# A change to a kernel

A Trainium2 kernel in Tile for eight cores. Each change is traced through the code before it is run; then its result is given, and at the end why.

## The inputs

From the reference program:

~~~python
kernel_name = 'mk_prb_d1_jaxref_r8_c1e1c4'
~~~

The reference program's inputs, by name, type and shape, before any split over the cores:

~~~text
L0_attn_x: bfloat16 [4, 512, 128]
L0_attn_Wq: bfloat16 [128, 128]
L0_attn_Wk: bfloat16 [128, 128]
L0_attn_Wv: bfloat16 [128, 128]
L0_attn_Wo: bfloat16 [128, 128]
L0_attn_W_down_kv: bfloat16 [128, 32]
L0_attn_W_up_k: bfloat16 [32, 128]
L0_attn_W_up_v: bfloat16 [32, 128]
L0_ffn_Wr: bfloat16 [8, 128]
L0_ffn_br: bfloat16 [8]
L0_ffn_W1: bfloat16 [8, 512, 128]
L0_ffn_b1: bfloat16 [8, 512]
L0_ffn_W2: bfloat16 [8, 128, 512]
L0_ffn_b2: bfloat16 [8, 128]
L0_ffn_ln_w: bfloat16 [128]
L0_ffn_ln_b: bfloat16 [128]
~~~

## The kernel

This version passes the check below.

~~~python
import numpy as np
import ml_dtypes
import concourse.bass as bass
import concourse.tile as tile
from concourse import mybir
from concourse.libnrt import PhysicalAddress
from concourse.replica_groups import get_dma_mask_from_physical
from concourse.libnrt import logical_to_physical_core_id
F32 = mybir.dt.float32
BF16 = mybir.dt.bfloat16
ALU = mybir.AluOpType
ACTF = mybir.ActivationFunctionType
C_DECAY = 0.01 * 0.01
NH = 16
E = 8
def input_shard_spec():
    return {"L0_attn_x": (("core_a", "core_b"), None, None)}
def _tables():
    u = np.arange(256)
    c = C_DECAY
    pos = np.exp(c * u)
    neg = np.exp(-c * u)
    rows = np.concatenate([pos, neg])[None, :].astype(np.float32)
    scale = 1.0 / (np.sqrt(np.float32(128.0)) + 1e-8)
    p = np.arange(128)
    cst = np.zeros((128, 260), np.float32)
    for t in (0, 1):
        v = 128 * t + p
        f = pos if t == 0 else neg
        d = np.exp(-c * np.abs(v[:, None] - v[None, :]))
        cst[:, 128 * t:128 * t + 128] = d / (f[v][:, None] * f[v][None, :])
    for q in range(128):
        cst[q, 256 + (q % 32) // 8] = scale
    return rows, cst
def kernel(tc, ins, outs):
    nc = tc.nc
    out = outs[0]
    rows_np, cst_np = _tables()
    rows_d = nc.inline_tensor(rows_np)
    cst_d = nc.inline_tensor(cst_np)
    id_d = nc.inline_tensor(np.eye(128).astype(ml_dtypes.bfloat16))
    ET = mybir.EngineType
    with (
        tc.sbuf_pool(name="c", bufs=1) as cp,
        tc.sbuf_pool(name="w", bufs=2) as wp,
        tc.psum_pool(name="big", bufs=3) as pbig,
        tc.psum_pool(name="sm", bufs=2) as psm,
        tc.manual_schedule(engines={ET.PE, ET.DVE, ET.Activation, ET.Pool, ET.SP}),
    ):
        def S(shape, dt, name):
            return cp.tile(shape, dt, name=name)
        def PF(name):
            return psm.tile([128, 512], F32, name=name, tag="sm")
        def PB(name):
            return psm.tile([128, 512], BF16, name=name, tag="sm")
        V, A, G, T, Y = nc.vector, nc.scalar, nc.gpsimd, nc.tensor, nc.sync
        x_bf = S([128, 4, 128], BF16, "x_bf")
        dec = S([128, 512], F32, "dec")
        ident = S([128, 128], BF16, "ident")
        cst = S([128, 260], F32, "cst")
        diag = cst[:, 0:256]
        mask4 = cst[:, 256:260]
        wr = S([8, 128], BF16, "wr")
        W1T = [S([128, 1, 512 * n], BF16, "W1T%d" % i) for i, n in enumerate((2, 3, 3))]
        W1I = [(0, 0), (0, 1), (1, 0), (1, 1), (1, 2), (2, 0), (2, 1), (2, 2)]
        W2T = [S([128, 4, 512], BF16, "W2Ta"), S([128, 4, 512], BF16, "W2Tb")]
        b1 = S([128, 128], BF16, "b1")
        wqkv = S([128, 4, 128], BF16, "wqkv")
        wd = S([128, 32], BF16, "wd")
        wu = S([32, 256], BF16, "wu")
        br = S([128, 8], BF16, "br")
        lnw = S([128, 128], BF16, "lnw")
        lnb = S([128, 128], BF16, "lnb")
        b2 = S([128, 128], BF16, "b2")
        zb = S([128, 512], BF16, "zb")
        ones = S([128, 128], BF16, "ones")
        mhalf = S([128, 4], F32, "mhalf")
        eps = S([128, 1], F32, "eps")
        junk = S([128, 1], F32, "junk")
        vA = S([128, 4, NH, 9], BF16, "vA")
        gat = S([128, 8, 2, 128], BF16, "gat")
        w1v = ins["L0_ffn_W1"].rearrange("e f h -> (e f) h")
        w2v = ins["L0_ffn_W2"].rearrange("e h f -> (e h) f")
        def row(nm, n):
            return ins[nm].rearrange("(o e) -> o e", o=1).to_broadcast([128, n])
        V.memset(eps[:], 1e-5)
        V.memset(zb[:], 0.0)
        V.memset(b2[:], 0.0)
        Y.dma_start(out=x_bf[:].rearrange("p (t s) d -> p t s d", t=2), in_=ins["L0_attn_x"][0].rearrange("(t p s) d -> p t s d", t=2, s=2))
        b1v = ins["L0_ffn_b1"].rearrange("e (c f) -> (e c) f", f=128)
        Y.dma_start(out=b1[64:96, :], in_=b1v)
        Y.dma_start(out=W1T[0][:], in_=w1v[0:1024, :], transpose=True)
        Y.dma_start(out=W1T[1][:], in_=w1v[1024:2560, :], transpose=True)
        A.dma_start(out=ident[:], in_=id_d[:, :])
        A.activation(junk[:], eps[:], ACTF.Sqrt)
        A.dma_start(out=b1[96:128, :], in_=b1v)
        A.dma_start(out=wqkv[:, 1, :], in_=ins["L0_attn_Wk"][:, :])
        A.dma_start(out=wqkv[:, 2, :], in_=ins["L0_attn_Wv"][:, :])
        for g in range(2):
            G.dma_start(out=b1[32 * g:32 * g + 32, :], in_=b1v)
        G.dma_start(out=wr[:], in_=ins["L0_ffn_Wr"][:, :])
        G.dma_start(out=wd[:], in_=ins["L0_attn_W_down_kv"][:, :])
        G.dma_start(out=wu[:, 0:128], in_=ins["L0_attn_W_up_k"][:, :])
        G.dma_start(out=wu[:, 128:256], in_=ins["L0_attn_W_up_v"][:, :])
        G.memset(ones[:], 1.0)
        G.memset(mhalf[:], -0.5)
        G.dma_start(out=br[:], in_=row("L0_ffn_br", 8))
        G.dma_start(out=cst[:], in_=cst_d[:, :])
        G.memset(vA[:], 1.0)
        hv = V.snap(V.partition_id() % 2)
        Y.dma_start(out=wqkv[:, 0, :], in_=ins["L0_attn_Wq"][:, :])
        Y.dma_start(out=dec[:], in_=rows_d[0:1, :].to_broadcast([128, 512]))
        Y.dma_start(out=W1T[2][:], in_=w1v[2560:4096, :], transpose=True)
        Y.dma_start(out=W2T[0][:], in_=w2v[0:512, :], transpose=True)
        Y.dma_start(out=W2T[1][:], in_=w2v[512:1024, :], transpose=True)
        def own(hr, t):
            return x_bf[:, bass.ds(hr * 2 + t, 1), :]
        def oth(hr, t):
            return x_bf[:, bass.ds((1 - hr) * 2 + t, 1), :]
        wps = pbig.tile([128, 1024], F32, name="wps", tag="big")
        for i in range(8):
            T.matmul(wps[:, 0:512], zb[:, 0:128], zb[:], start=True, stop=True)
        st = S([128, 4, 6], F32, "st")
        mv = S([128, 4, 2], F32, "mv")
        ve = S([128, 4], F32, "ve")
        rstd = S([128, 4], F32, "rstd")
        xn = S([128, 4, 128], BF16, "xn")
        xnT = S([128, 512], BF16, "xnT")
        for t in range(2):
            V.bn_stats(st[:, t:t + 1, :], own(hv, t))
        for t in range(2):
            V.bn_aggr(mv[:, t, :], st[:, t, :])
        A.activation(ve[:, 0:2], mv[:, 0:2, 1], ACTF.Sqrt, bias=eps[:])
        V.reciprocal(rstd[:, 0:2], ve[:, 0:2])
        for t in range(2):
            V.tensor_scalar(xn[:, t:t + 1, :], own(hv, t), mv[:, t, 0:1], rstd[:, t:t + 1], ALU.subtract, ALU.mult)
        xo = S([128, 2, 128], BF16, "xo")
        gT = S([128, E, 4, 256], BF16, "gT")
        hps = {}
        def up_tile(e):
            hps[e] = pbig.tile([128, 4, 256], F32, name="hp", tag="big")
        def up_bias(e, first):
            for k in range(2):
                for m in range(2):
                    g = 32 * (2 * k + m)
                    r = g + (e + k) * 4 + 2 * m
                    st_ = first or k == 1
                    T.matmul(hps[e + k][:, 2 * m:2 * m + 2, :], b1[g:g + 32, :], ident[g:g + 32, r:r + 2].unsqueeze(2).to_broadcast([32, 2, 256]), start=st_, stop=not st_)
        def up_mm(e, first):
            for c in range(4):
                wi, wj = W1I[e]
                f0 = wj * 512 + c * 128
                T.matmul(hps[e][:, c, :], W1T[wi][:, 0, f0:f0 + 128], xnT[:, 0:256], start=(first and c % 2 == 0), stop=(not first and c % 2 == 1))
        def gelu(e):
            A.activation(gT[:, e, :, :], hps[e][:], ACTF.Gelu)
        psn = PB("ps_n")
        for t in range(2):
            T.transpose(psn[:, t * 128:(t + 1) * 128], xn[:, t, :], ident[:])
        V.tensor_copy(xnT[:, 0:256], psn[:, 0:256])
        up_tile(0)
        up_tile(1)
        up_bias(0, True)
        up_mm(0, False)
        up_mm(1, False)
        gelu(0)
        gelu(1)
        V.tensor_copy(xo[:], x_bf[:, bass.ds(hv * 2, 2), :])
        for t in range(2):
            V.bn_stats(st[:, 2 + t:3 + t, :], oth(hv, t))
        for t in range(2):
            V.bn_aggr(mv[:, 2 + t, :], st[:, 2 + t, :])
        V.tensor_scalar_add(ve[:, 2:4], mv[:, 2:4, 1], 1e-5)
        G.tensor_tensor(rstd[:, 2:4], ve[:, 2:4], mhalf[:, 0:2], ALU.pow)
        xnN = S([128, 512], BF16, "xnN")
        def natcopy(t):
            G.tensor_copy(xnN[:, 256 * t:256 * t + 256].rearrange("k (p s) -> k s p", s=2), xnT[:, 256 * t:256 * t + 256].rearrange("k (s p) -> k s p", s=2))
        natcopy(0)
        G.dma_start(out=b2[0:8, :], in_=ins["L0_ffn_b2"][:, :])
        G.dma_start(out=lnb[:], in_=row("L0_ffn_ln_b", 128))
        G.dma_start(out=lnw[:], in_=row("L0_ffn_ln_w", 128))
        G.dma_start(out=wqkv[:, 3, :], in_=ins["L0_attn_Wo"][:, :])
        wrT = S([128, 8], BF16, "wrT")
        xT = S([128, 256], BF16, "xT")
        psx = PB("ps_x")
        T.transpose(psx[:, 256:264], wr[:], ident[0:8, 0:8])
        for t in range(2):
            T.transpose(psx[:, t * 128:(t + 1) * 128], xo[:, t, :], ident[:])
        sT = S([128, 128], BF16, "sT")
        aT = S([32, 128], BF16, "aT")
        mkv = S([128, 256], BF16, "mkv")
        pss = PF("ps_s")
        T.matmul(pss[:, 0:128], wqkv[:, 1, :], ident[:], start=True, stop=False)
        T.matmul(pss[:, 0:128], wqkv[:, 2, :], ident[:], start=False, stop=True)
        V.tensor_copy(wrT[:], psx[:, 256:264])
        V.tensor_copy(xT[:], psx[:, 0:256])
        V.tensor_copy(sT[:], pss[:, 0:128])
        up_tile(2)
        up_mm(2, True)
        for t in range(2):
            V.tensor_scalar(xn[:, 2 + t:3 + t, :], oth(hv, t), mv[:, 2 + t, 0:1], rstd[:, 2 + t:3 + t], ALU.subtract, ALU.mult)
        Sm = S([128, 8], F32, "Sm")
        lg = S([128, 2, 8], F32, "lg")
        lt = S([128, 2, 8], F32, "lt")
        mx = S([128, 2, 8], F32, "mx")
        dd = S([128, 2], F32, "dd")
        th = S([128, 2], F32, "th")
        w2 = S([128, 2], F32, "w2")
        cw = S([128, 8, 2], F32, "cw")
        up_tile(3)
        up_bias(2, False)
        psa = PF("ps_a")
        T.matmul(psa[0:32, 0:128], wd[:], sT[:], start=True, stop=True)
        V.tensor_copy(aT[:], psa[0:32, 0:128])
        rps = PF("rps")
        T.matmul(rps[:, 0:8], ones[:], wrT[:], start=True, stop=True)
        for a in range(2):
            T.matmul(rps[:, 8 + a * 8:16 + a * 8], xT[:, a * 128:(a + 1) * 128], wrT[:], start=True, stop=True)
        V.tensor_copy(Sm[:], rps[:, 0:8])
        for a in range(2):
            V.scalar_tensor_tensor(lt[:, a, :], Sm[:], mv[:, a, 0:1], rps[:, 8 + a * 8:16 + a * 8], ALU.mult, ALU.subtract, reverse1=True)
        for a in range(2):
            V.scalar_tensor_tensor(lg[:, a, :], lt[:, a, :], rstd[:, a:a + 1], br[:], ALU.mult, ALU.add)
        gelu(2)
        up_mm(3, False)
        gelu(3)
        pst = PB("ps_t")
        for t in range(2):
            T.transpose(pst[:, t * 128:(t + 1) * 128], xn[:, 2 + t, :], ident[:])
        V.tensor_copy(xnT[:, 256:512], pst[:, 0:256])
        natcopy(1)
        psm_ = PF("ps_m")
        T.matmul(psm_[:, 0:256], aT[:], wu[:], start=True, stop=True)
        V.tensor_copy(mkv[:], psm_[:, 0:256])
        up_tile(4)
        up_mm(4, True)
        for a in range(2):
            V.max(mx[:, a, :], lg[:, a, :])
        V.tensor_sub(dd[:], mx[:, :, 0], mx[:, :, 1])
        qsb = S([128, 2, 256], BF16, "qsb")
        qm = S([128, 2, 4, 256], BF16, "qm")
        up_tile(5)
        up_bias(4, False)
        gelu(4)
        qps = PF("qps")
        T.matmul(qps[:, 0:256], wqkv[:, 0, :], xnT[:, 0:256], start=True, stop=True)
        dself = dec[:].rearrange("p (b u) -> p b u", b=4)[:, 0::3, :]
        def nat(ap):
            return ap.rearrange("k (b p s) -> k b s p", b=2, s=2)
        def perm(ap):
            return ap.rearrange("k (s b p) -> k b s p", s=2, b=2)
        dsf = dec[:].rearrange("k (b p s) -> k b s p", b=4, s=2)[:, 0::3, :, :]
        for b in range(2):
            V.tensor_tensor(nat(qsb[:, 0, :])[:, b], perm(qps[:, 0:256])[:, b], dsf[:, b], ALU.mult)
        V.tensor_tensor(qsb[:, 1, :].rearrange("k (p s) -> k s p", s=2), qps[:, 0:256].rearrange("k (s p) -> k s p", s=2), dec[:, bass.ds(hv * 256, 256)].rearrange("k (p s) -> k s p", s=2), ALU.mult)
        up_mm(5, False)
        kT = S([128, 512], BF16, "kT")
        kps = PF("kps")
        T.matmul(kps[:], mkv[:, 0:128], xnT[:], start=True, stop=True)
        for b in range(2):
            V.tensor_tensor(nat(kT[:, 0:256])[:, b], perm(kps[:, 0:256])[:, b], dsf[:, b], ALU.mult)
        V.scalar_tensor_tensor(kT[:, 256:512].rearrange("k (p s) -> k s p", s=2), kps[:, 256:512].rearrange("k (s p) -> k s p", s=2), float(np.exp(-C_DECAY * 256.0)), dec[:, bass.ds((1 - hv) * 256, 256)].rearrange("k (p s) -> k s p", s=2), ALU.mult, ALU.mult)
        gelu(5)
        up_tile(6)
        up_mm(6, True)
        for j in range(4):
            V.tensor_scalar(qm[:, :, j, :], qsb[:], mask4[:, j:j + 1], None, ALU.mult)
        up_tile(7)
        up_bias(6, False)
        gelu(6)
        up_mm(7, False)
        A.activation(th[:], dd[:], ACTF.Tanh, scale=0.5)
        gelu(7)
        vps = PF("vps")
        for t in range(4):
            T.matmul(vps[:, t * 128:(t + 1) * 128], xnN[:, t * 128:(t + 1) * 128], mkv[:, 128:256], start=True, stop=True)
        V.tensor_copy(vA[:, :, :, 0:8], vps[:].rearrange("p (t h d) -> p t h d", t=4, h=NH))
        V.tensor_scalar(w2[:], th[:], -0.5, 0.5, ALU.mult, ALU.add)
        for a in range(2):
            V.tensor_scalar(lt[:, a, :], lg[:, a, :], mx[:, a, 1:2], w2[:, a:a + 1], ALU.is_ge, ALU.mult)
            V.tensor_scalar(cw[:, :, a], lg[:, a, :], mx[:, a, 0:1], th[:, a:a + 1], ALU.is_ge, ALU.mult)
        V.tensor_add(cw[:], cw[:], lt[:].rearrange("p a e -> p e a"))
        acc = S([128, 2, 128], F32, "acc")
        xnf = S([128, 2, 128], F32, "xnf")
        xlb = S([128, 2, 128], F32, "xlb")
        for a in range(2):
            G.tensor_scalar(xnf[:, a:a + 1, :], xo[:, a:a + 1, :], mv[:, a, 0:1], rstd[:, a:a + 1], ALU.subtract, ALU.mult)
        for a in range(2):
            G.tensor_tensor(xlb[:, a:a + 1, :], xo[:, a:a + 1, :], lnb[:].unsqueeze(1), ALU.add)
        G.memset(gat[:], 0.0)
        base = S([128, 2, 128], F32, "base")
        fin = S([128, 2, 128], BF16, "fin")
        oT = S([128, 256], BF16, "oT")
        G.memset(oT[:], 0.0)
        yps, tmps = {}, {}
        def moe_down(e):
            if e % 2 == 0:
                yps[e // 2] = psm.tile([128, 4, 128], F32, name="yp", tag="sm")
            yp = yps[e // 2]
            for a in range(2):
                T.matmul(yp[:, (e % 2) * 2 + a, :], ident[:, e:e + 1].to_broadcast([128, 128]), b2[:], start=True, stop=False)
                for c in range(4):
                    T.matmul(yp[:, (e % 2) * 2 + a, :], gT[:, e, c, a * 128:(a + 1) * 128], W2T[e // 4][:, c, (e % 4) * 128:(e % 4 + 1) * 128], start=False, stop=(c == 3))
        def moe_add(k, first=False):
            tmp = wp.tile([128, 4, 128], F32, name="tmp", tag="tmp")
            V.tensor_tensor(tmp[:], yps[k][:], cw[:, 2 * k:2 * k + 2, :].rearrange("p e a -> p (e a)").unsqueeze(2).to_broadcast([128, 4, 128]), ALU.mult)
            for q in range(2):
                G.tensor_tensor(acc[:], xnf[:] if first and q == 0 else acc[:], tmp[:, 2 * q:2 * q + 2, :], ALU.add)
        st2 = S([128, 2, 6], F32, "st2")
        mv2 = S([128, 2, 2], F32, "mv2")
        ve2 = S([128, 2], F32, "ve2")
        rs2 = S([128, 2], F32, "rs2")
        def moe_stats():
            for a in range(2):
                V.bn_stats(st2[:, a, :], acc[:, a, :])
            for a in range(2):
                V.bn_aggr(mv2[:, a, :], st2[:, a, :])
            V.tensor_scalar_add(ve2[:], mv2[:, :, 1], 1e-12)
            G.tensor_tensor(rs2[:], ve2[:], mhalf[:, 0:2], ALU.pow)
        def moe_last(k):
            for q in range(2):
                for t in range(2):
                    V.scalar_tensor_tensor(acc[:, t, :], yps[k][:, 2 * q + t, :], cw[:, 2 * k + q, t:t + 1], acc[:, t, :], ALU.mult, ALU.add)
        def moe_base():
            for t in range(2):
                V.scalar_tensor_tensor(base[:, t, :], acc[:, t, :], mv2[:, t, 0:1], lnw[:], ALU.subtract, ALU.mult)
            for t in range(2):
                V.scalar_tensor_tensor(base[:, t, :], base[:, t, :], rs2[:, t:t + 1], xlb[:, t, :], ALU.mult, ALU.add)
        tiles = []
        for a in range(2):
            n = [(a, 2, 0), (a, 2, 1), (a, 3, 0), (a, 3, 1), (a, 1 - a, 0), (a, 1 - a, 1)]
            d = [(a, a, 0), (a, a, 1)]
            tiles += [n[0], n[1], n[2], n[3], d[0], n[4], d[1], n[5]] if a == 0 else [n[0], n[1], d[0], n[2], n[3], n[4], d[1], n[5]]
        NT = len(tiles)
        sps, exs, ops = {}, {}, {}
        def scores(i):
            a, kt, gp = tiles[i]
            var = 1 if kt >= 2 else 0
            sp = pbig.tile([128, 2, 4, 128], F32, name="sp", tag="big")
            sps[i] = sp
            for gg in range(2):
                g = gp * 2 + gg
                T.matmul(sp[:, gg, :, :], kT[32 * g:32 * g + 32, kt * 128:(kt + 1) * 128], qm[32 * g:32 * g + 32, var, :, a * 128:(a + 1) * 128], start=True, stop=True)
            if kt == a:
                V.tensor_tensor(sp[:].rearrange("p g j u -> p (g j) u"), sp[:].rearrange("p g j u -> p (g j) u"), diag[:, a * 128:(a + 1) * 128].unsqueeze(1).to_broadcast([128, 8, 128]), ALU.mult)
        def expo(i):
            ex = wp.tile([128, 8, 128], BF16, name="ex", tag="ex", bufs=4)
            exs[i] = ex
            A.activation(ex[:], sps[i][:].rearrange("p g j u -> p (g j) u"), ACTF.Exp)
        def av(i):
            a, kt, gp = tiles[i]
            if i % 8 == 0:
                ops[a] = PF("op")
            for hh in range(8):
                head = gp * 8 + hh
                T.matmul(ops[a][:, head * 9:head * 9 + 9], exs[i][:, hh, :], vA[:, kt, head, :], start=(i % 8 == 0 and hh == 0), stop=(i % 8 == 7 and hh == 7))
        ons = {}
        def fin1(a):
            ons[a] = wp.tile([128, NH, 8], BF16, name="on", tag="on")
            ov = ops[a][:, 0:144].rearrange("p (h d) -> p h d", d=9)
            rc = wp.tile([128, NH, 1], F32, name="rc", tag="rc")
            V.reciprocal(rc[:], ov[:, :, 8:9])
            V.tensor_tensor(ons[a][:], ov[:, :, 0:8], rc[:].to_broadcast([128, NH, 8]), ALU.mult)
        def fin2(a):
            ps = PB("ps_ot")
            T.transpose(ps[:, 0:128], ons[a][:].rearrange("p h d -> p (h d)"), ident[:])
            V.tensor_copy(oT[:, a * 128:(a + 1) * 128], ps[:, 0:128])
        def fin3(a):
            ps = psm.tile([128, 4, 128], F32, name="ps_f", tag="sm")
            p0 = 64 * a
            for t in range(2):
                T.matmul(ps[:, t, :], oT[:, t:256:2], wqkv[:, 3, :], start=True, stop=True)
            V.tensor_add(fin[p0:p0 + 64, :, :], ps[p0:p0 + 64, 0:2, :], base[p0:p0 + 64, :, :])
        outv = out.rearrange("b s d -> (b s) d").rearrange("(r p t) d -> p r t d", r=8, t=2)
        def gather(cc, a):
            recv = cc.sems[a]
            p0 = 64 * a
            for arm in tc.SwitchCoreId([ET.Pool]):
                rank = arm.logical % 8
                dst = arm.logical - rank
                me = arm.pa.phys
                dphys = logical_to_physical_core_id(dst, arm.node_id_4)
                dpa = PhysicalAddress.from_phys(dphys, node_id=arm.node_id_4)
                mask = get_dma_mask_from_physical(me, dphys)
                cc.remote_dma(gat[p0:p0 + 64, rank, :, :], fin[p0:p0 + 64, :, :], remote_sem=recv, pid=dpa.pnc, routing_id=dpa.rid, dma_engine_mask=mask)
                if rank == 0:
                    tot = 0
                    for r in range(8):
                        tot += bin(get_dma_mask_from_physical(logical_to_physical_core_id(dst + r, arm.node_id_4), dphys)).count("1")
                    cc.wait_inc(recv, tot, acquire=[gat[p0:p0 + 64, :, :, :]])
            Y.dma_start(out=outv[p0:p0 + 64], in_=gat[p0:p0 + 64, :, :, :])
        def warm(a, n):
            for _ in range(n):
                T.matmul(ops[a][:, 256:512], zb[:, 0:128], zb[:, 0:256], start=False, stop=False)
        with tc.collective(replica_groups=[list(range(8))], shared_outs=[gat[:]], sems=2) as cc:
            scores(0)
            moe_down(0)
            scores(1)
            moe_down(1)
            scores(2)
            moe_add(0, True)
            moe_down(2)
            scores(4)
            moe_down(3)
            moe_add(1)
            expo(0)
            expo(1)
            expo(2)
            for k in range(7):
                a = k // 4
                if k in (1, 3):
                    scores(2 * k + 4)
                scores(2 * k + 3)
                if k in (2, 4):
                    scores(2 * k + 4)
                if k == 4:
                    moe_last(3)
                    moe_stats()
                av(2 * k)
                if k < 4:
                    av(2 * k + 1)
                    moe_down(4 + k)
                    if k == 1:
                        moe_add(2)
                    if k == 3:
                        fin1(0)
                if k == 4:
                    warm(a, 3)
                    scores(14)
                if k == 5:
                    fin2(0)
                    moe_base()
                    warm(a, 3)
                if k == 6:
                    warm(a, 3)
                    fin3(0)
                if k >= 4:
                    warm(a, 2)
                    av(2 * k + 1)
                if k == 6:
                    gather(cc, 0)
                expo(2 * k + 3)
                if k < 6:
                    expo(2 * k + 4)
            av(14)
            av(15)
            fin1(1)
            fin2(1)
            fin3(1)
            gather(cc, 1)
~~~

## The check

Each version is built for the chip and then run in the instruction-level simulator with its race detector on. The run must end, and the outputs must be finite and agree with the reference within bounds. A version can fail by a data race, a semaphore race, a deadlock, NaN or inf, wrong values, a read of memory that it has not written, or a refusal by the build. The simulator fills memory that was never written with NaN and refuses most reads of bytes that still belong to an earlier tile. Tile gives a tile its slot at its first write; tiles of one tag take their slots in the order in which the code first writes them, while other ready work may be reordered; a deadlock over slots is found when the kernel is built.

## Change 1, to the kernel above

~~~diff
--- before.py
+++ after.py
@@ -10,9 +10,14 @@
 BF16 = mybir.dt.bfloat16
 ALU = mybir.AluOpType
 ACTF = mybir.ActivationFunctionType
+AX = mybir.AxisListType
+I32 = mybir.dt.int32
 C_DECAY = 0.01 * 0.01
+SCALE = 1.0 / (np.sqrt(np.float32(128.0)) + 1e-8)
 NH = 16
 E = 8
+CLAMP = 10000.0
+SAFE_SCORE = 60.0
 def input_shard_spec():
     return {"L0_attn_x": (("core_a", "core_b"), None, None)}
 def _tables():
@@ -31,14 +36,24 @@
         cst[:, 128 * t:128 * t + 128] = d / (f[v][:, None] * f[v][None, :])
     for q in range(128):
         cst[q, 256 + (q % 32) // 8] = scale
-    return rows, cst
+    blk = np.zeros((128, 256), np.float32)
+    blk[:, 0:128] = np.eye(128)
+    blk[:, 128:256] = (p[:, None] // 8) == (p[None, :] % 16)
+    lim = np.zeros((2, 128, 2, 512), np.float32)
+    for h in range(2):
+        for a in range(2):
+            q = 256 * h + 128 * a + p
+            keys = np.concatenate([256 * h + u, 256 * (1 - h) + u])
+            lim[h, :, a, :] = CLAMP * np.exp(-c * np.abs(q[:, None] - keys[None, :]))
+    return rows, cst, blk, lim
 def kernel(tc, ins, outs):
     nc = tc.nc
     out = outs[0]
-    rows_np, cst_np = _tables()
+    rows_np, cst_np, blk_np, lim_np = _tables()
     rows_d = nc.inline_tensor(rows_np)
     cst_d = nc.inline_tensor(cst_np)
-    id_d = nc.inline_tensor(np.eye(128).astype(ml_dtypes.bfloat16))
+    id_d = nc.inline_tensor(blk_np.astype(ml_dtypes.bfloat16))
+    lim_d = nc.inline_tensor(lim_np)
     ET = mybir.EngineType
     with (
         tc.sbuf_pool(name="c", bufs=1) as cp,
@@ -56,7 +71,9 @@
         V, A, G, T, Y = nc.vector, nc.scalar, nc.gpsimd, nc.tensor, nc.sync
         x_bf = S([128, 4, 128], BF16, "x_bf")
         dec = S([128, 512], F32, "dec")
-        ident = S([128, 128], BF16, "ident")
+        idb = S([128, 256], BF16, "idb")
+        ident = idb[:, 0:128]
+        blk = idb[:, 128:256]
         cst = S([128, 260], F32, "cst")
         diag = cst[:, 0:256]
         mask4 = cst[:, 256:260]
@@ -91,7 +108,7 @@
         Y.dma_start(out=b1[64:96, :], in_=b1v)
         Y.dma_start(out=W1T[0][:], in_=w1v[0:1024, :], transpose=True)
         Y.dma_start(out=W1T[1][:], in_=w1v[1024:2560, :], transpose=True)
-        A.dma_start(out=ident[:], in_=id_d[:, :])
+        A.dma_start(out=idb[:], in_=id_d[:, :])
         A.activation(junk[:], eps[:], ACTF.Sqrt)
         A.dma_start(out=b1[96:128, :], in_=b1v)
         A.dma_start(out=wqkv[:, 1, :], in_=ins["L0_attn_Wk"][:, :])
@@ -155,7 +172,7 @@
             A.activation(gT[:, e, :, :], hps[e][:], ACTF.Gelu)
         psn = PB("ps_n")
         for t in range(2):
-            T.transpose(psn[:, t * 128:(t + 1) * 128], xn[:, t, :], ident[:])
+            T.transpose(psn[:, t * 128:(t + 1) * 128], xn[:, t, :], ident)
         V.tensor_copy(xnT[:, 0:256], psn[:, 0:256])
         up_tile(0)
         up_tile(1)
@@ -184,13 +201,13 @@
         psx = PB("ps_x")
         T.transpose(psx[:, 256:264], wr[:], ident[0:8, 0:8])
         for t in range(2):
-            T.transpose(psx[:, t * 128:(t + 1) * 128], xo[:, t, :], ident[:])
+            T.transpose(psx[:, t * 128:(t + 1) * 128], xo[:, t, :], ident)
         sT = S([128, 128], BF16, "sT")
         aT = S([32, 128], BF16, "aT")
         mkv = S([128, 256], BF16, "mkv")
         pss = PF("ps_s")
-        T.matmul(pss[:, 0:128], wqkv[:, 1, :], ident[:], start=True, stop=False)
-        T.matmul(pss[:, 0:128], wqkv[:, 2, :], ident[:], start=False, stop=True)
+        T.matmul(pss[:, 0:128], wqkv[:, 1, :], ident, start=True, stop=False)
+        T.matmul(pss[:, 0:128], wqkv[:, 2, :], ident, start=False, stop=True)
         V.tensor_copy(wrT[:], psx[:, 256:264])
         V.tensor_copy(xT[:], psx[:, 0:256])
         V.tensor_copy(sT[:], pss[:, 0:128])
@@ -225,7 +242,7 @@
         gelu(3)
         pst = PB("ps_t")
         for t in range(2):
-            T.transpose(pst[:, t * 128:(t + 1) * 128], xn[:, 2 + t, :], ident[:])
+            T.transpose(pst[:, t * 128:(t + 1) * 128], xn[:, 2 + t, :], ident)
         V.tensor_copy(xnT[:, 256:512], pst[:, 0:256])
         natcopy(1)
         psm_ = PF("ps_m")
@@ -270,6 +287,10 @@
         up_mm(7, False)
         A.activation(th[:], dd[:], ACTF.Tanh, scale=0.5)
         gelu(7)
+        sq = S([128, 768], BF16, "sq")
+        qk2 = S([128, 2], F32, "qk2")
+        G.tensor_tensor(sq[:, 0:256], qsb[:, 0, :], qsb[:, 0, :], ALU.mult)
+        G.tensor_tensor(sq[:, 256:768], kT[:], kT[:], ALU.mult)
         vps = PF("vps")
         for t in range(4):
             T.matmul(vps[:, t * 128:(t + 1) * 128], xnN[:, t * 128:(t + 1) * 128], mkv[:, 128:256], start=True, stop=True)
@@ -287,6 +308,92 @@
         for a in range(2):
             G.tensor_tensor(xlb[:, a:a + 1, :], xo[:, a:a + 1, :], lnb[:].unsqueeze(1), ALU.add)
         G.memset(gat[:], 0.0)
+        slow = S([128, 2, 128], BF16, "slow")
+        G.memset(slow[:], 0.0)
+        nrm = pbig.tile([128, 1024], F32, name="nrm", tag="big")
+        def norms():
+            T.matmul(nrm[:, 0:256], blk, sq[:, 0:256], start=True, stop=True)
+            T.matmul(nrm[:, 512:1024], blk, sq[:, 256:768], start=True, stop=True)
+            V.tensor_reduce(qk2[:, 0:1], nrm[:, 0:256], AX.X, ALU.max)
+            V.tensor_reduce(qk2[:, 1:2], nrm[:, 512:1024], AX.X, ALU.max)
+        qk_d = tc.dram_tile([16, 2], F32, name="qk_d")
+        qkb = S([128, 16, 2], F32, "qkb")
+        sf = S([128, 16], F32, "sf")
+        sf1 = S([128, 1], F32, "sf1")
+        unsafe = S([128, 1], I32, "unsafe")
+        def flag():
+            Y.dma_start(out=qk_d, in_=qk2[0:16, :])
+            Y.dma_start(out=qkb[:].rearrange("p h t -> p (h t)"), in_=qk_d.rearrange("h t -> (h t)").rearrange("(o e) -> o e", o=1).to_broadcast([128, 32]))
+            V.tensor_tensor(sf[:], qkb[:, :, 0], qkb[:, :, 1], ALU.mult)
+            V.tensor_scalar(sf[:], sf[:], float((SAFE_SCORE / SCALE) ** 2), None, ALU.is_le)
+            V.tensor_reduce(sf1[:], sf[:], AX.X, ALU.min)
+            V.tensor_scalar(unsafe[:], sf1[:], 0.5, None, ALU.is_lt)
+        kd = tc.dram_tile([128, 512], BF16, name="kd")
+        qd = tc.dram_tile([128, 512], BF16, name="qd")
+        vd = tc.dram_tile([NH, 4, 128, 8], BF16, name="vd")
+        qn = S([128, 2, 2, 128], BF16, "qn")
+        qs = S([128, 2, 2, 128], F32, "qs")
+        lim = S([128, 2, 512], F32, "lim")
+        ilim = S([128, 2, 512], F32, "ilim")
+        euler = S([128, 1], F32, "euler")
+        minus1 = S([128, 1], F32, "minus1")
+        kb = S([128, 8, 512], BF16, "kb")
+        vb = S([128, 4096], BF16, "vb")
+        pr = S([128, 8, 512], F32, "pr")
+        pe = S([128, 512], F32, "pe")
+        so = S([128, 8], F32, "so")
+        sm = S([128, 1], F32, "sm")
+        def reduce_last(buf, n, op):
+            while n > 1:
+                n //= 2
+                G.tensor_tensor(buf[..., 0:n], buf[..., 0:n], buf[..., n:2 * n], op)
+        def slow_attention():
+            reg = G.value_load(unsafe[0:1, 0:1], min_val=0, max_val=1)
+            with tc.If(reg != 0, preferred_fallthrough_block=False):
+                hp = G.snap(G.partition_id() % 2)
+                G.dma_start(out=kd, in_=kT[:])
+                G.dma_start(out=qd, in_=qsb[:].rearrange("k v u -> k (v u)"))
+                for t in range(4):
+                    G.dma_start(out=vd[:, t].rearrange("h p d -> p h d"), in_=vA[:, t, :, 0:8])
+                G.dma_start(out=lim[:], in_=lim_d[bass.ds(hp, 1), :, :, :].rearrange("o p a k -> (o p) a k"))
+                G.memset(euler[:], float(np.e))
+                G.memset(minus1[:], -1.0)
+                with nc.allow_non_contiguous_dma("fallback only"):
+                    for a in range(2):
+                        for v in range(2):
+                            G.dma_start(out=qn[:, a, v, :], in_=qd[:, v * 256 + a * 128:v * 256 + a * 128 + 128].rearrange("k q -> q k"))
+                G.tensor_scalar(qs[:], qn[:], float(SCALE), None, ALU.mult)
+                G.tensor_tensor(ilim[:], lim[:], minus1[:].unsqueeze(2).to_broadcast([128, 2, 512]), ALU.pow)
+                for h in range(NH):
+                    G.dma_start(out=kb[:].rearrange("p d k -> p (d k)"), in_=kd[8 * h:8 * h + 8, :].rearrange("(o d) k -> o (d k)", o=1).to_broadcast([128, 4096]))
+                    G.dma_start(out=vb[:], in_=vd[h:h + 1].rearrange("o t p d -> o (t p d)").to_broadcast([128, 4096]))
+                    for a in range(2):
+                        for v in range(2):
+                            G.tensor_tensor(pr[:, :, v * 256:v * 256 + 256], kb[:, :, v * 256:v * 256 + 256], qs[:, a, v, 8 * h:8 * h + 8].unsqueeze(2).to_broadcast([128, 8, 256]), ALU.mult)
+                        for n in (4, 2, 1):
+                            G.tensor_tensor(pr[:, 0:n, :], pr[:, 0:n, :], pr[:, n:2 * n, :], ALU.add)
+                        sc = pr[:, 0, :]
+                        G.tensor_tensor(sc[:, a * 128:a * 128 + 128], sc[:, a * 128:a * 128 + 128], diag[:, a * 128:a * 128 + 128], ALU.mult)
+                        G.tensor_tensor(sc, sc, ilim[:, a, :], ALU.mult)
+                        G.tensor_scalar(sc, sc, -1.0, 1.0, ALU.max, ALU.min)
+                        G.tensor_tensor(sc, sc, lim[:, a, :], ALU.mult)
+                        G.tensor_copy(pe[:], sc)
+                        n = 256
+                        while n:
+                            lo, hi = pe[:, 0:n], pe[:, n:2 * n]
+                            G.tensor_tensor(lo, lo, hi, ALU.subtract)
+                            G.tensor_scalar(lo, lo, 0.0, None, ALU.max)
+                            G.tensor_tensor(lo, lo, hi, ALU.add)
+                            n //= 2
+                        G.tensor_copy(sm[:], pe[:, 0:1])
+                        G.tensor_scalar(sc, sc, sm[:, 0:1], None, ALU.subtract)
+                        G.tensor_tensor(pe[:], euler[:].to_broadcast([128, 512]), sc, ALU.pow)
+                        G.tensor_tensor(pr[:], vb[:].rearrange("p (k d) -> p d k", d=8), pe[:].unsqueeze(1).to_broadcast([128, 8, 512]), ALU.mult)
+                        reduce_last(pe[:], 512, ALU.add)
+                        reduce_last(pr[:], 512, ALU.add)
+                        G.tensor_tensor(sm[:], pe[:, 0:1], minus1[:], ALU.pow)
+                        G.tensor_copy(so[:], pr[:, :, 0])
+                        G.tensor_scalar(slow[:, a, 8 * h:8 * h + 8], so[:], sm[:, 0:1], None, ALU.mult)
         base = S([128, 2, 128], F32, "base")
         fin = S([128, 2, 128], BF16, "fin")
         oT = S([128, 256], BF16, "oT")
@@ -360,9 +467,10 @@
             rc = wp.tile([128, NH, 1], F32, name="rc", tag="rc")
             V.reciprocal(rc[:], ov[:, :, 8:9])
             V.tensor_tensor(ons[a][:], ov[:, :, 0:8], rc[:].to_broadcast([128, NH, 8]), ALU.mult)
+            V.copy_predicated(ons[a][:].rearrange("p h d -> p (h d)"), unsafe[:].to_broadcast([128, 128]), slow[:, a, :])
         def fin2(a):
             ps = PB("ps_ot")
-            T.transpose(ps[:, 0:128], ons[a][:].rearrange("p h d -> p (h d)"), ident[:])
+            T.transpose(ps[:, 0:128], ons[a][:].rearrange("p h d -> p (h d)"), ident)
             V.tensor_copy(oT[:, a * 128:(a + 1) * 128], ps[:, 0:128])
         def fin3(a):
             ps = psm.tile([128, 4, 128], F32, name="ps_f", tag="sm")
@@ -395,6 +503,7 @@
             scores(0)
             moe_down(0)
             scores(1)
+            norms()
             moe_down(1)
             scores(2)
             moe_add(0, True)
@@ -421,6 +530,8 @@
                     moe_down(4 + k)
                     if k == 1:
                         moe_add(2)
+                        flag()
+                        slow_attention()
                     if k == 3:
                         fin1(0)
                 if k == 4:
~~~

### Trace

1. The hunks, in order.
   - Constants AX, I32, SCALE, CLAMP and SAFE_SCORE appear.
   - `_tables` also returns `blk` [128,256] and `lim` [2,128,2,512].
   - `ident` becomes a slice of a wider SBUF tile `idb`, with `blk` beside it. Its DMA and all `ident[:]` uses change accordingly.
   - Pool computes `sq` after `gelu(7)`.
   - `slow`, a PSUM tile `nrm` under tag "big", `norms()`, `flag()`, DRAM tiles `qk_d`, `kd`, `qd`, `vd`, many SBUF tiles and `slow_attention()` inside `tc.If` are added.
   - `fin1` gains `copy_predicated`.
   - `norms()` is called after `scores(1)`. `flag()` and `slow_attention()` are called at k=1.

2. Identity hunk. `id_d` is [128,256] bf16, and `A.dma_start(out=idb[:], in_=id_d[:, :])` fills both halves. `ident[0:8, 0:8]`, `ident[g:g + 32, r:r + 2]` and `ident[:, e:e + 1]` slice an access pattern whose row is now 256 elements long. The partition still comes from dim 0 and columns 0..127 still hold the eye. `blk[p, q]` is 1 where p//8 equals q%16, so as stationary operand it makes output row q the sum over the eight rows of head q%16. Rows 0..15 are the sixteen heads, which matches `qk2[0:16, :]`. Closed.

3. Who writes `sq` before it is read? `qsb[:, 0, :]` is written by the two Vector ops over b, and `kT` by its three Vector ops, all earlier in the code. Pool squares columns 0..255 and 256..767, and 256 + 512 = 768 fills the tile. Pool touches SBUF only. The matmuls read both ranges, and Tile orders Pool to TensorE. Every byte has a writer.

4. PSUM slots. `nrm` is [128,1024] fp32: 4 KiB, two banks. Tag "big" keeps 3 × 2 = 6 banks and "sm" keeps 2, so eight remain in use. The matmuls write columns 0..255 (first bank) and 512..1023 (second bank), each within one bank with `start=True`. The reduces read exactly 0..255 and 512..1023, so the unwritten 256..511 are never read.

5. Can the extra "big" tile form a cycle? `nrm` is declared early but first written in `norms()`. The sequence is therefore hp6, hp7, sp0, sp1, nrm, sp2, sp4.
   - On strict rotation, sp2 takes sp0's slot and waits for `expo(0)`; sp4 takes sp1's and waits for `expo(1)`. On free choice, sp2 can take nrm's after the two reduces.
   - `expo(0)` and `expo(1)` stand later in the text, but on Activation, and need only sp0, sp1 and `ex` slots, of which there are four. Before the change, sp4 already waited on an exp written later.
   - The extra PE work in front is `moe_down(0)`, the norms and `moe_down(1)`, taking the two "sm" slots as before. `moe_down(2)` stands after `scores(2)` and waits for `moe_add(0)` on Vector. Vector there needs the diagonal ops already issued, the nrm reduces, and yp0. None of these depends on `moe_down(2)`.
   - Middle trip: k=1 issues `scores(6)`, `scores(5)`, `av(2)`, `av(3)`. Their slots come from earlier exps, as before. The last tile, sp15 at k=6, waits on an exp of an earlier tile. No cycle.

6. Does the new flag chain block? On Vector at k=1: `moe_add(2)`, then the product over `qkb`. `qkb` waits for two SP DMAs, the first waiting for `qk2`, written back at `norms()`. The second DMA reads the DRAM tile the first writes. The Trainium skill's DMA page states that the same queue does not order these and a completion wait is needed; Tile tracks the `qk_d` dependency and issues that wait. Pool at `value_load` waits for `unsafe`. Pool work ahead is `moe_add(0..2)`, so Vector's `tmp` slots (two) are not held behind it. No engine in the chain waits on Pool work placed after the load. Only time is lost.

7. The branch. Is anything outside left dependent on a write that may be skipped? `slow` is memset to zero before, and `fin1` reads `slow[:, a, :]` either way. `unsafe` is written in all 128 rows since `qkb` is broadcast to all partitions. All instructions inside are Pool instructions or Pool DMAs, and the loaded value is a Pool register. `kd`, `qd`, `vd`, `lim`, `kb`, `vb` are written inside before being read inside.

8. Shapes inside.
   - `kd[8 * h:8 * h + 8, :]` gives 8 × 512 = 4096, equal to `kb`. `vd[h:h+1]` gives 4 × 128 × 8 = 4096, equal to `vb`.
   - `pr` products are [128,8,256] on both sides; `pr[:, 0:n]` folds 4, 2, 1. h=15 uses rows 120..127.
   - `qn` loads 128 × 128 single elements, 16384 runs per DMA, split into four DMAs under `allow_non_contiguous_dma`. Over 16 engines that is 1024 each. The skill names a descriptor carveout of 16 KiB per partition, without a count that refuses this. It stays a residual doubt.

9. Values on that branch. Queries and own keys carry `dsf` factors; `diag` cancels them for tile a. The keys are own half then other half, as in `lim`. The subtract, `max 0`, add triple forms the maximum; `euler ** sc` has exponents at most 0; the sum is at least 1 before `** -1`. Both branches approximate the same softmax, with the clamp added on this one. Below the 60 bound the mask is 0 and `ons` is untouched.

10. `copy_predicated`: out bf16 [128,128], mask int32 broadcast from [128,1], data bf16 [128,128], all starting at partition 0. That avoids the different-quadrant hang of the Vector page. The skill does not give a dtype rule for the mask, and the argument order of `tensor_reduce` is likewise not settled by the printed lines.

11. Space. Additions are about 16 KiB for `pr`, 8 + 8 for `kb` and `vb`, 4 + 4 for `lim` and `ilim`, plus under 9 KiB of the rest: near 49 KiB. Existing large tiles are `gT` 16 KiB, weights 16 KiB and smaller ones, so the sum stays far below 208 KiB.

12. Weighing. No slot cycle, missing writer or unordered pair was found. The riskiest new access is `fin1`'s read of `slow` after a conditional writer, closed by `G.memset(slow[:], 0.0)` and Tile's dependency on the If block. What remains is a refusal by the builder over the element-wise DMA or an operand form. The forecast is that the version passes.

Verdict before the run: it passes the check (chance of passing: 71 in 100).

### Result

The version was refused by the build.

~~~text
ValueError: DMA of tensor qn_376 needs 16384 descriptors, 1025 per DMA engine including its semaphore entry when spread over all 16 engines; the Pool's descriptor ring holds 1022 data descriptors plus one semaphore entry per engine, so at most 16352 data descriptors in all. One descriptor moves the last dimension of the access pattern, a run of 1 element(s) of 2 bytes, and the other dimensions repeat it 16384 times in total (access pattern [[512, 128], [1, 128], [1, 1]]). Split this dma_start into several smaller ones (along the last dimension for a long row, along the first for many rows).
ant_traceback:   File "test.py", line 542, in test_kernel
_ret = kernel(tc, ins, outs)
File "kernel.py", line 604, in kernel
slow_attention()
File "kernel.py", line 414, in slow_attention
G.dma_start(out=qn[:, a, v, :], in_=qd[:, v * 256 + a * 128:v * 256 + a * 128 + 128].rearrange("k q -> q k"))
I-571:  PL DMACopy wait:S[DMASW3_88]>=32 wait:S[DMASW5_88]>=32 out=[sym_ap(qn_376)] in=[sym_ap(qd_374)] queue=qPoolDynamic mode=Copy oob_is_err=True cce_op=AluOpType.bypass single_packet=False ant_dge_precooked=False  update:S[DMASW3_88]+=16 layer=timed_kernel
~~~

## Trying a fix

Step 8 counted this DMA's 16384 runs, 1024 per engine, but left it a doubt. The message adds one semaphore entry, giving 1025, against 1022 data entries plus one. Halving `k` gives 128 × 64 = 8192 runs, 512 + 1 per engine; the next largest, the `vd` stores, have 2048.

~~~diff
--- before.py
+++ after.py
@@ -362,5 +362,6 @@
                     for a in range(2):
                         for v in range(2):
-                            G.dma_start(out=qn[:, a, v, :], in_=qd[:, v * 256 + a * 128:v * 256 + a * 128 + 128].rearrange("k q -> q k"))
+                            for k0 in (0, 64):
+                                G.dma_start(out=qn[:, a, v, k0:k0 + 64], in_=qd[k0:k0 + 64, v * 256 + a * 128:v * 256 + a * 128 + 128].rearrange("k q -> q k"))
                 G.tensor_scalar(qs[:], qn[:], float(SCALE), None, ALU.mult)
                 G.tensor_tensor(ilim[:], lim[:], minus1[:].unsqueeze(2).to_broadcast([128, 2, 512]), ALU.pow)
~~~

Each of the eight loads keeps 128 partitions outermost and needs 513 entries per engine, below the ring's 1023. The two halves write disjoint columns that together fill `qn`, so `qs` reads only written bytes. No space is added. The build stopped in `slow_attention()`, so a refusal of a later Pool operand form, of the int32 mask in `copy_predicated`, or over slots could still be hidden; these weigh moderately. Chance of passing: 70 in 100.

The patched version passed the check.

The pass confirms the count: with `k` halved the build accepts every load, and the later operand forms, slots and values hold in the check; nothing was run on a chip. The patch cures the fault for the check and gives up nothing of the change, since the same bytes reach `qn`. The check ran one set of inputs, so it does not by itself prove the fallback's values. No other printed Pool DMA needs splitting.

## Why change 1 failed

The rule is that each Pool DMA must fit its descriptors into the ring on its own. The ring's exact size comes from the message; the Trainium skill's page on hangs gives the Pool queue's carveout of 16 KiB per partition, and its DMA page makes one descriptor move one contiguous run. Before the change no Pool load transposed element by element. `nc.allow_non_contiguous_dma` permits the pattern and does not enlarge the ring.

On a chip. The build refuses this version, so no program exists and nothing reaches a chip.

The trace in hindsight. Step 8 reached the line and the count, then left it a doubt whether the ring could hold them. The split into four is no relief, since each of the four DMAs holds all its runs by itself.

The carveout could have been turned into a bound. The skill gives 16-byte descriptors and puts the rx and tx rings in two groups of 16 partitions: 16 KiB / 16 bytes is 1024 entries if one partition serves one engine's ring on one side. That mapping is an inference. 1024 data entries plus the semaphore entry already exceed it, so refusal should have ranked first. Step 12 named the refusal as a remaining risk and still forecast a pass. Its other doubt, over an operand form, did not come true: the patched version built and ran.

Step 5 has false details that do not touch the refusal. `moe_down(0)` and `moe_down(1)` fill one "sm" tile, `yps[0]`, not two. `yps[1]`, first written in `moe_down(2)`, needs the slot of `vps`, which the copy into `vA` releases, and does not wait for `moe_add(0)`. No diagonal op stands before `moe_add(0)` either, since the first belongs to `scores(4)`.

The last claim of step 6 about engines is too wide. Vector does wait on Pool work placed after the load: for `slow` in `fin1(0)` and for `rs2` in `moe_base()`. Both waits stand after the write of `unsafe` that the load needs, so they close no cycle.

To carry over. When a change adds a Pool-queue DMA, multiply out its contiguous runs for each single `dma_start` (with a strided last dimension every element is one run), divide by the engines it is spread over, 16 here, add the semaphore entry and compare with the ring's 1022 data descriptors plus one per engine.
